# A change to a kernel

A Trainium2 kernel in Tile for eight cores. Each change is traced through the code before it is run; then its result is given, and at the end why.

## The inputs

From the reference program:

~~~python
kernel_name = 'mk_xattn_ffn_d1_seqx_r8_fcc498'
~~~

The reference program's inputs, by name, type and shape, before any split over the cores:

~~~text
x: bfloat16 [16, 128, 256]
ctx_512: bfloat16 [16, 128, 64]
L0_ffn_wg_router: bfloat16 [32, 256]
L0_ffn_w_gate: bfloat16 [32, 256, 176]
L0_ffn_w_up: bfloat16 [32, 256, 176]
L0_ffn_w_down: bfloat16 [32, 176, 256]
L0_ffn_ws_gate: bfloat16 [256, 352]
L0_ffn_ws_up: bfloat16 [256, 352]
L0_ffn_ws_down: bfloat16 [352, 256]
~~~

## The kernel

This version passes the check below.

~~~python
import numpy as np
import ml_dtypes
import concourse.bass as bass
import concourse.tile as tile
from concourse import mybir
from concourse.libnrt import get_dma_mask_from_physical, logical_to_physical_core_id, PhysicalAddress
_N_CORES = 8
BF = mybir.dt.bfloat16
F32 = mybir.dt.float32
ALU = mybir.AluOpType
ACTF = mybir.ActivationFunctionType
AX = mybir.AxisListType
NE = 32
CAP = 768.0
N_WARM = 18
IF_ENG = [mybir.EngineType.PE, mybir.EngineType.DVE, mybir.EngineType.Activation]
def input_shard_spec() -> dict[str, tuple]:
    return {
        "x": (("core_a", "core_b", "hbm"), None, None),
        "ctx_512": (("core_a", "core_b", "hbm"), None, None),
    }
def _const_table():
    p = np.arange(128)
    ident = np.eye(128)
    tri = (p[:, None] < p[None, :]).astype(np.float64)
    sel = np.zeros((128, 4, 128))
    for r in range(4):
        for q in range(128):
            sel[8 * r + q // 16, r, q] = 1.0
    cols = [ident, tri, sel.reshape(128, 512)]
    return np.concatenate(cols, axis=1).astype(ml_dtypes.bfloat16)
def _lt_table():
    t = np.zeros((8, 8, 128))
    for pid in range(8):
        t[pid, :pid, :] = 1.0
    return t.reshape(8, 1024).astype(ml_dtypes.bfloat16)
def kernel(tc: tile.TileContext, ins: dict, outs: list) -> None:
    nc = tc.nc
    out = outs[0]
    x, ctx = ins["x"], ins["ctx_512"]
    wr = ins["L0_ffn_wg_router"]
    wg, wu, wd = ins["L0_ffn_w_gate"], ins["L0_ffn_w_up"], ins["L0_ffn_w_down"]
    sg, su, sd = ins["L0_ffn_ws_gate"], ins["L0_ffn_ws_up"], ins["L0_ffn_ws_down"]
    ctab = nc.inline_tensor(_const_table(), name="ctab")
    ltab = nc.inline_tensor(_lt_table(), name="ltab")
    wt_dram = [nc.dram_tensor(f"wt_dram{b}", [NE, 128], BF) for b in range(2)]
    with (
        tc.sbuf_pool(name="const", bufs=1) as cp,
        tc.sbuf_pool(name="wts", bufs=1) as wp,
        tc.sbuf_pool(name="act", bufs=1) as ap,
        tc.sbuf_pool(name="rot", bufs=4) as rp,
        tc.psum_pool(name="ps", bufs=1) as pp,
    ):
        def order(insts):
            for prev, nxt in zip(insts, insts[1:]):
                tc.add_manual_dep(nxt.ins, prev.ins.name, mybir.DependencyInfo(
                    mybir.DependencyClass.NoSync, mybir.DependencyReason.DATA))
        def pa(shape, dt=F32):
            return pp.tile(shape, dt, tag="a", bufs=3, name="psa")
        def pm(shape, dt=F32):
            return pp.tile(shape, dt, tag="m", bufs=2, name="psm")
        qp = [ap.tile([128, 2, 4, 4, 32], BF, name=f"qp{b}") for b in range(2)]
        kp = ap.tile([128, 4, 4, 32], BF, name="kp")
        ones = cp.tile([128, 128], BF, name="ones")
        recv = [ap.tile([128, 7, 256], BF, name=f"recv{b}") for b in range(2)]
        vaug = ap.tile([128, 2, 8, 9], BF, name="vaug")
        warm = cp.tile([1, 1], F32, name="warm")
        mhalf = cp.tile([128, 1], F32, name="mhalf")
        nc.gpsimd.memset(mhalf[:], -0.5)
        nc.gpsimd.memset(kp[:], 0.0)
        nc.gpsimd.memset(vaug[:, :, :, 8:9], 1.0)
        nc.gpsimd.memset(kp[:, :, :, 8:9], 1.0)
        nc.vector.memset(warm[:], 0.0)
        nc.vector.memset(ones[:], 1.0)
        nc.vector.memset(qp[0][:], 0.0)
        nc.vector.memset(qp[1][:], 0.0)
        xs = ap.tile([128, 2, 256], BF, name="xs")
        nc.sync.dma_start(out=xs[:], in_=x[:, :, :].rearrange("b s e -> s b e"))
        cs = ap.tile([128, 2, 64], BF, name="cs")
        nc.scalar.dma_start(out=cs[:], in_=ctx[:, :, :].rearrange("b s e -> s b e"))
        ca = cp.tile([128, 128], BF, name="ca")
        nc.sync.dma_start(out=ca[:], in_=ctab[:, 0:128])
        nc.scalar.activation(warm[:], warm[:], ACTF.Exp)
        cb = cp.tile([128, 640], BF, name="cb")
        ident = ca[:, 0:128]
        tri = cb[:, 0:128]
        sel = cb[:, 128:640]
        wrs = cp.tile([NE, 256], BF, name="wrs")
        lt = cp.tile([1, 8, 128], BF, name="lt")
        pid = nc.sync.partition_id()
        wgt, wut = [], []
        for c in range(4):
            g_t = wp.tile([128, 8, 2, 176], BF, name=f"wg{c}")
            u_t = wp.tile([128, 8, 2, 176], BF, name=f"wu{c}")
            for h in range(2):
                lo = 8 * c + 4 * h
                for t_, w_ in ((g_t, wg), (u_t, wu)):
                    nc.sync.dma_start(
                        out=t_[:, 4 * h:4 * h + 4, :, :],
                        in_=w_[lo:lo + 4, :, :].rearrange("e (p k) f -> p e k f", k=2),
                    )
            wgt.append(g_t)
            wut.append(u_t)
            if c == 0:
                nc.sync.dma_start(out=cb[:], in_=ctab[:, 128:768])
                nc.sync.dma_start(out=wrs[:], in_=wr[:, :])
                nc.sync.dma_start(out=lt[:], in_=ltab[bass.ds(pid, 1), :].rearrange("o (r t) -> o r t", r=8))
        rgt = [wp.tile([128, 2, 3, 8, 16], BF, name=f"rg{c}") for c in range(4)]
        rut = [wp.tile([128, 2, 3, 8, 16], BF, name=f"ru{c}") for c in range(4)]
        sgt = wp.tile([128, 2, 384], BF, name="sgt")
        sut = wp.tile([128, 2, 384], BF, name="sut")
        sdt = wp.tile([128, 3, 256], BF, name="sdt")
        nc.sync.dma_start(out=sgt[:, :, 0:352], in_=sg[:, :].rearrange("(p k) f -> p k f", k=2))
        nc.sync.dma_start(out=sut[:, :, 0:352], in_=su[:, :].rearrange("(p k) f -> p k f", k=2))
        nc.sync.dma_start(out=sdt[:, 0:2, :], in_=sd[0:256, :].rearrange("(k p) d -> p k d", p=128))
        nc.sync.dma_start(out=sdt[0:96, 2, :], in_=sd[256:352, :])
        wdf = wp.tile([128, NE, 256], BF, name="wdf")
        wdr = wp.tile([128, 12, 256], BF, name="wdr")
        for c in range(4):
            nc.sync.dma_start(
                out=wdf[:, 8 * c:8 * c + 8, :],
                in_=wd[8 * c:8 * c + 8, 0:128, :].rearrange("e p d -> p e d"),
            )
        for e in range(NE):
            r, pc = divmod(e, 8)
            nc.sync.dma_start(
                out=wdr[16 * pc:16 * pc + 16, 3 * r:3 * r + 3, :],
                in_=wd[e, 128:176, :].rearrange("(j q) d -> q j d", j=3),
            )
        def bn(st, i, src):
            i_ = nc.vector.bn_stats(st[:, i, :], src)
            return i_
        def layernorm_stats(st, tag):
            mv = rp.tile([128, 2], F32, name="mv", tag=f"mv{tag}", bufs=2)
            ag0 = nc.vector.bn_aggr(mv[:], st[:])
            rs = rp.tile([128, 1], F32, name="rs", tag=f"rs{tag}", bufs=2)
            ve = rp.tile([128, 1], F32, name="ve", tag=f"ve{tag}", bufs=2)
            ag = nc.vector.tensor_scalar(ve[:], mv[:, 1:2], 1e-5, None, op0=ALU.add)
            pw = nc.gpsimd.tensor_tensor(rs[:], ve[:], mhalf[:], ALU.pow)
            return mv, rs, pw, ag
        ln1, bns = [], []
        for b in range(2):
            st = rp.tile([128, 1, 6], F32, name="st", tag="stq", bufs=2)
            bns.append(bn(st, 0, xs[:, b, :]))
            ln1.append(layernorm_stats(st, "q"))
        pool_seq = [ln1[0][2], ln1[1][2]]
        nc.scalar.copy(kp[:, :, :, 0:8], cs[:].rearrange("p b (j k d) -> p (b j) k d", j=2, k=4))
        nc.scalar.copy(vaug[:, :, :, 0:8], cs[:].rearrange("p b (k d) -> p b k d", k=8))
        sq = rp.tile([128, 16, 8], F32, name="sq", bufs=1)
        cv = cs[:].rearrange("p b (k d) -> p (b k) d", d=8)
        sq_i = nc.vector.tensor_tensor(sq[:], cv, cv, ALU.mult)
        kn = rp.tile([128, 16], F32, name="kn", bufs=1)
        kn_i = nc.vector.reduce_sum(kn[:], sq[:], axis=AX.X)
        kb = rp.tile([128, 16], BF, name="kb", bufs=1)
        kb_i = nc.vector.tensor_scalar(kb[:], kn[:], 110.0, None, op0=ALU.is_gt)
        kps = pm([128, 4, 128], BF)
        for i in range(4):
            nc.tensor.transpose(kps[:, i, :], kp[:, i].rearrange("p k d -> p (k d)"), ident)
        kT = ap.tile([128, 4, 128], BF, name="kT")
        nc.scalar.copy(kT[:], kps[:])
        fps = pm([1, 16])
        nc.tensor.matmul(fps[:], lhsT=ones[:, 0:1], rhs=kb[:], start=True, stop=True)
        flag = ap.tile([1, 1], mybir.dt.int32, name="flag")
        fl_i = nc.vector.tensor_reduce(flag[:], fps[:], axis=AX.X, op=ALU.max)
        qT = [[ap.tile([128, 4, 128], BF, name=f"qT{b}{j}") for j in range(2)] for b in range(2)]
        def q_transposes(b, ps):
            r_ = []
            for j in range(2):
                qps = ps([128, 4, 128], BF)
                for g in range(4):
                    nc.tensor.transpose(qps[:, g, :], qp[b][:, j, g].rearrange("p k d -> p (k d)"), ident)
                if j == 1 and b == 0:
                    nc.scalar.copy(qT[b][j][:], qps[:])
                else:
                    r_.append(nc.vector.tensor_copy(qT[b][j][:], qps[:]))
            return r_
        def subtract_max(b):
            for j in range(2):
                mxs = rp.tile([128, 4, 4], F32, name="mxs", bufs=2)
                for h in range(2):
                    S = pa([128, 2, 4, 128])
                    for k2 in range(2):
                        k = 2 * h + k2
                        for g in range(4):
                            nc.tensor.matmul(
                                S[:, k2, g, :], lhsT=qT[b][j][32 * k:32 * k + 8, g, :],
                                rhs=kT[32 * k:32 * k + 8, 2 * b + j, :], start=True, stop=True)
                    nc.vector.tensor_reduce(mxs[:, 2 * h:2 * h + 2, :], S[:], axis=AX.X, op=ALU.max)
                nc.vector.tensor_scalar(
                    qp[b][:, j, :, :, 8], mxs[:].rearrange("p k g -> p g k"), -1.0, None, op0=ALU.mult)
            q_transposes(b, pm)
        dve = [[], []]
        for b in range(2):
            for j in range(2):
                dve[b].append(nc.vector.tensor_scalar(
                    qp[b][:, j, :, :, 0:8],
                    xs[:, b, 128 * j:128 * j + 128].rearrange("p (k g d) -> p g k d", k=4, g=4),
                    ln1[b][0][:, 0:1], ln1[b][1][:], op0=ALU.subtract, op1=ALU.mult))
            if b == 0:
                dve[b] += q_transposes(b, pa)
                unsafe = nc.values_load(flag[0:1, 0:1], engines=IF_ENG, min_val=0, max_val=1)
            else:
                dve[b] += q_transposes(b, pm)
            with tc.If(unsafe > 0):
                subtract_max(b)
        order([bns[0], ln1[0][3], sq_i, bns[1], ln1[1][3]] + dve[0][0:2] + [kn_i, kb_i, dve[0][2], fl_i]
              + dve[1] + [nc.vector.memset(recv[b][:], 0.0) for b in range(2)])
        x1, xnT, los, ln2, dvs, t_is, av_is, warms = [], [], [], [], [], [], [], []
        for b in range(2):
            x1_ = ap.tile([128, 256], F32, name=f"x1_{b}")
            st = rp.tile([128, 2, 6], F32, name="st", tag="sth", bufs=2)
            dv = []
            for j in range(2):
                o = pm([128, 16, 9])
                for h in range(2):
                    t_ = pa([128, 2, 512])
                    for k2 in range(2):
                        k = 2 * h + k2
                        t_i = nc.tensor.matmul(
                            t_[:, k2, :], lhsT=kT[32 * k:32 * k + 9, 2 * b + j, :],
                            rhs=qT[b][j][32 * k:32 * k + 9].rearrange("p g s -> p (g s)"), start=True, stop=True)
                    t_is.append(t_i)
                    p_ = rp.tile([128, 8, 128], BF, name="p", tag="P", bufs=4)
                    last_exp = nc.scalar.activation(
                        p_[:].rearrange("p g s -> p (g s)"), t_[:].rearrange("p k s -> p (k s)"), ACTF.Exp,
                        scale=float(1.0 / np.sqrt(8.0)))
                    for i in range(8):
                        kk = 4 * j + 2 * h + i // 4
                        av_i = nc.tensor.matmul(o[:, 8 * h + i, :], lhsT=p_[:, i, :], rhs=vaug[:, b, kk, :], start=True, stop=True)
                    av_is.append(av_i)
                rc = rp.tile([128, 16, 1], F32, name="rc", bufs=2)
                cols = slice(128 * j, 128 * j + 128)
                dv.append(nc.vector.reciprocal(rc[:], o[:, :, 8:9]))
                at = rp.tile([128, 16, 8], F32, name="at", bufs=2)
                dv.append(nc.vector.tensor_tensor(at[:], o[:, :, 0:8], rc[:].to_broadcast([128, 16, 8]), ALU.mult))
                dv.append(nc.vector.tensor_tensor(
                    x1_[:, cols], at[:].rearrange("p h d -> p (h d)"), xs[:, b, cols], ALU.add))
                dv.append(bn(st, j, x1_[:, cols]))
            mv2, rs2, pw2, ag = layernorm_stats(st, "h")
            dv.append(ag)
            h_ = ap.tile([128, 256], BF, name=f"hi{b}")
            hi_i = nc.vector.tensor_scalar(h_[:], x1_[:], mv2[:, 0:1], rs2[:], op0=ALU.subtract, op1=ALU.mult)
            hps = pm([128, 8, 128], BF)
            for i in range(N_WARM if b == 0 else 0):
                warms.append(nc.tensor.transpose(hps[:, 2 + i % 6, :], ident, ident))
            for k in range(2):
                nc.tensor.transpose(hps[:, k, :], h_[:, k::2], ident)
            hT = ap.tile([128, 2, 128], BF, name=f"hT{b}")
            ht_i = nc.vector.tensor_copy(hT[:], hps[:, 0:2, :])
            xf = rp.tile([128, 256], F32, name="xf", bufs=2)
            xi = nc.gpsimd.tensor_scalar(xf[:], x1_[:], mv2[:, 0:1], rs2[:], op0=ALU.subtract, op1=ALU.mult)
            lo_ = rp.tile([128, 256], BF, name="lo", bufs=2)
            li = nc.gpsimd.tensor_tensor(lo_[:], xf[:], h_[:], ALU.subtract)
            x1.append(x1_)
            xnT.append(hT)
            los.append(lo_)
            ln2.append([pw2, xi, li])
            dvs.append((dv, hi_i, ht_i))
        order([av_is[3], warms[0]])
        order([t_is[5], warms[1]])
        order([warms[5], t_is[6], av_is[4], warms[6]])
        order([warms[11], t_is[7], av_is[5], warms[12]])
        def pack(c):
            for k in range(2):
                for d_, w_ in ((rgt[c], wgt[c]), (rut[c], wut[c])):
                    packs[c].append(nc.gpsimd.tensor_copy(d_[:, k], w_[:, :, k, 128:176].rearrange("p e (j q) -> p j e q", j=3)))
        packs = [[], [], [], []]
        for c in range(4):
            pack(c)
        order(pool_seq + packs[0] + ln2[0] + packs[1] + ln2[1] + packs[2] + packs[3])
        for t_ in (sgt, sut):
            nc.gpsimd.memset(t_[:, :, 352:384], 0.0)
        nc.gpsimd.memset(sdt[96:128, 2, :], 0.0)
        wrT = cp.tile([128, 2, NE], BF, name="wrT")
        wps = pm([128, 2, NE], BF)
        for k in range(2):
            nc.tensor.transpose(wps[:, k, :], wrs[:, k::2], ident[0:NE, 0:NE])
        wrt_i = nc.vector.tensor_copy(wrT[:], wps[:])
        masks, wgts = [], []
        NEG = -3.0e38
        def route(b):
            seq = []
            lps = pm([128, 2, 128], BF)
            for k in range(2):
                nc.tensor.transpose(lps[:, k, :], los[b][:, k::2], ident)
            loT = rp.tile([128, 2, 128], BF, name="loT", bufs=2)
            seq.append(nc.vector.tensor_copy(loT[:], lps[:]))
            lg = pm([128, NE])
            for i, src in enumerate((xnT[b], loT)):
                for k in range(2):
                    nc.tensor.matmul(lg[:], lhsT=src[:, k, :], rhs=wrT[:, k, :], start=(i + k == 0), stop=(i + k == 2))
            lc = rp.tile([128, NE + 2], F32, name="lc", bufs=2)
            nc.vector.memset(lc[:, NE:NE + 2], NEG)
            seq.append(nc.vector.tensor_copy(lc[:, 0:NE], lg[:]))
            m8 = rp.tile([128, 8], F32, name="m8", bufs=2)
            seq.append(nc.vector.max(m8[:], lc[:, 0:NE]))
            seq.append(nc.vector.memset(m8[:, 6:8], NEG))
            er = rp.tile([128, NE + 2], F32, name="er", bufs=2)
            seq.append(nc.vector.match_replace(er[:], m8[:], lc[:], -3.3e38))
            mk = ap.tile([128, NE], BF, name=f"mk{b}")
            seq.append(nc.vector.tensor_scalar(mk[:], er[:, 0:NE], -3.2e38, None, op0=ALU.is_lt))
            masks.append(mk)
            z = rp.tile([128, NE], F32, name="z", bufs=2)
            seq.append(nc.vector.tensor_scalar(z[:], lc[:, 0:NE], m8[:, 0:1], -1.0, op0=ALU.subtract, op1=ALU.add))
            sz = rp.tile([128, NE], F32, name="sz", bufs=2)
            si = nc.scalar.activation(sz[:], z[:], ACTF.Silu)
            order([last_exp, si])
            dz = rp.tile([128, NE], F32, name="dz", bufs=2)
            seq.append(nc.vector.tensor_tensor(dz[:], z[:], sz[:], ALU.subtract))
            seq.append(nc.vector.reciprocal(dz[:], dz[:]))
            ee = rp.tile([128, NE], F32, name="ee", bufs=2)
            seq.append(nc.vector.tensor_tensor(ee[:], sz[:], dz[:], ALU.mult))
            es = rp.tile([128, NE], F32, name="es", bufs=2)
            seq.append(nc.vector.tensor_tensor(es[:], ee[:], mk[:], ALU.mult))
            zz = rp.tile([128, 2], F32, name="zz", bufs=2)
            seq.append(nc.vector.reduce_sum(zz[:, 0:1], ee[:], axis=AX.X))
            seq.append(nc.vector.reduce_sum(zz[:, 1:2], es[:], axis=AX.X))
            den = rp.tile([128, 1], F32, name="den", bufs=2)
            seq.append(nc.vector.scalar_tensor_tensor(den[:], zz[:, 0:1], 1e-20, zz[:, 1:2], op0=ALU.mult, op1=ALU.add))
            rd = rp.tile([128, 1], F32, name="rd", bufs=2)
            seq.append(nc.vector.reciprocal(rd[:], den[:]))
            wt = ap.tile([128, NE], F32, name=f"wt{b}")
            seq.append(nc.vector.tensor_scalar(wt[:], es[:], rd[:], None, op0=ALU.mult))
            wgts.append(wt)
            return seq
        routes = [route(b) for b in range(2)]
        cps = pm([2, NE])
        for b in range(2):
            nc.tensor.matmul(cps[:], lhsT=ones[:, 0:2], rhs=masks[b][:], start=(b == 0), stop=(b == 1))
        cnt = ap.tile([2, NE], BF, name="cnt")
        cnt_i = nc.vector.tensor_copy(cnt[:], cps[:])
        allc = ap.tile([2, 8, NE], BF, name="allc")
        with tc.collective(replica_groups=[list(range(8))], shared_outs=[allc[:]], sems=1) as cc:
            inc = cc.remote_dma_broadcast_einops(allc[:], cnt[:], remote_sem=cc.sems[0], repeat="R p f -> S p R f")
            cc.wait_inc(cc.sems[0], inc, acquire=[allc[:]])
        tall = [ap.tile([128, 44, 128], BF, name=f"tall{b}") for b in range(2)]
        shh = [ap.tile([128, 3, 128], BF, name=f"shh{b}") for b in range(2)]
        def glu(b, n, gw, uw, dst):
            gu = pa([128, 2, 4, 128])
            g_, u_ = gu[:, 0], gu[:, 1]
            for i in range(n):
                for k in range(2):
                    nc.tensor.matmul(g_[:, i, :], lhsT=gw(i, k), rhs=xnT[b][:, k, :], start=(k == 0), stop=(k == 1))
            for i in range(n):
                for k in range(2):
                    nc.tensor.matmul(u_[:, i, :], lhsT=uw(i, k), rhs=xnT[b][:, k, :], start=(k == 0), stop=(k == 1))
            s_ = rp.tile([128, 4, 128], BF, name="s", tag="silu", bufs=4)
            si = nc.scalar.activation(s_[:, 0:n, :], g_[:, 0:n, :], ACTF.Silu)
            order([last_exp, si])
            return nc.vector.tensor_tensor(dst, s_[:, 0:n, :], u_[:, 0:n, :], ALU.mult)
        def gate_up(b):
            tm = []
            for c in range(4):
                for h in range(2):
                    tm.append(glu(b, 4,
                        lambda i, k: wgt[c][:, 4 * h + i, k, 0:128],
                        lambda i, k: wut[c][:, 4 * h + i, k, 0:128],
                        tall[b][:, 11 * c + 4 * h:11 * c + 4 * h + 4, :]))
                tm.append(glu(b, 3,
                    lambda i, k: rgt[c][:, k, i].rearrange("p e q -> p (e q)"),
                    lambda i, k: rut[c][:, k, i].rearrange("p e q -> p (e q)"),
                    tall[b][:, 11 * c + 8:11 * c + 11, :]))
            tm.append(glu(b, 3,
                lambda i, k: sgt[:, k, 128 * i:128 * i + 128],
                lambda i, k: sut[:, k, 128 * i:128 * i + 128],
                shh[b][:, :, :]))
            return tm
        tm = gate_up(0)
        r0, r1 = routes
        order(dvs[0][0] + [dvs[0][1], dvs[0][2]] + dvs[1][0] + tm[0:1] + [dvs[1][1]] + tm[1:2]
              + [dvs[1][2], wrt_i] + r0[0:1] + tm[2:3] + r0[1:7] + tm[3:4] + r1[0:1] + tm[4:5] + r1[1:7] + tm[5:6]
              + [cnt_i] + r0[7:11] + tm[6:7] + r0[11:] + r1[7:9] + tm[7:8] + r1[9:] + tm[8:])
        wbc, wrm = [], []
        for b in range(2):
            pos = pm([128, NE])
            nc.tensor.matmul(pos[:], lhsT=tri, rhs=masks[b][:], start=True, stop=False)
            if b == 1:
                nc.tensor.matmul(pos[:], lhsT=ones, rhs=masks[0][:], start=False, stop=False)
            for r in range(8):
                nc.tensor.matmul(pos[:], lhsT=lt[0:1, r, :], rhs=allc[0:1, r, :], start=False, stop=(r == 7))
            wm = rp.tile([128, NE], BF, name="wm", bufs=2)
            nc.vector.scalar_tensor_tensor(wm[:], pos[:], CAP - 0.5, wgts[b][:], op0=ALU.is_lt, op1=ALU.mult)
            wtp = pm([NE, 128], BF)
            nc.tensor.transpose(wtp[:], wm[:], ident)
            wT = rp.tile([NE, 128], BF, name="wT", bufs=2)
            nc.vector.tensor_copy(wT[:], wtp[:])
            nc.sync.dma_start(out=wt_dram[b][:, :], in_=wT[:])
            rps = pm([128, 4, 128])
            for r in range(4):
                nc.tensor.matmul(rps[:, r, :], lhsT=sel[0:NE, 128 * r:128 * r + 128], rhs=wT[:], start=True, stop=True)
            wr_ = ap.tile([128, 4, 128], BF, name=f"wrm{b}")
            nc.scalar.copy(wr_[:], rps[:])
            wb_ = ap.tile([128, NE, 128], BF, name=f"wbc{b}")
            nc.sync.dma_start(
                out=wb_[:].rearrange("p e t -> p (e t)"),
                in_=wt_dram[b][:, :].rearrange("e t -> (e t)").unsqueeze(0).to_broadcast([128, NE * 128]),
            )
            wbc.append(wb_)
            wrm.append(wr_)
        last_glu = gate_up(1)[-1]
        def down(b):
            y = pm([128, 256])
            for i in range(3):
                nc.tensor.matmul(y[:], lhsT=shh[b][:, i, :], rhs=sdt[:, i, :], start=(i == 0), stop=False)
            for c in range(4):
                t0 = 11 * c
                hh = rp.tile([128, 11, 128], BF, name="hh", bufs=3)
                h0 = nc.vector.tensor_tensor(hh[:, 0:8, :], tall[b][:, t0:t0 + 8, :], wbc[b][:, 8 * c:8 * c + 8, :], ALU.mult)
                h1 = nc.vector.tensor_tensor(
                    hh[:, 8:11, :], tall[b][:, t0 + 8:t0 + 11, :],
                    wrm[b][:, c:c + 1, :].to_broadcast([128, 3, 128]), ALU.mult)
                order([last_glu, h0])
                order([last_glu, h1])
                for i in range(11):
                    rhs = wdf[:, 8 * c + i, :] if i < 8 else wdr[:, 3 * c + i - 8, :]
                    nc.tensor.matmul(y[:], lhsT=hh[:, i, :], rhs=rhs, start=False, stop=(c == 3 and i == 10))
            f_ = ap.tile([128, 256], BF, name=f"fin{b}")
            nc.vector.tensor_tensor(f_[:], y[:], x1[b][:], ALU.add)
            return f_
        N_ENG = 16
        with tc.collective(replica_groups=[list(range(8))], shared_outs=[recv[0][:], recv[1][:]], sems=2) as oc:
            fins = []
            for b in range(2):
                f_ = down(b)
                fins.append(f_)
                nc.sync.dma_start(out=out[b, :, :], in_=f_[:])
                for arm in tc.SwitchCoreId([mybir.EngineType.Pool], n=128):
                    rank = arm.logical % 8
                    root_log = arm.logical - rank
                    if rank != 0:
                        dst = PhysicalAddress.from_phys(logical_to_physical_core_id(root_log))
                        mask = get_dma_mask_from_physical(arm.pa.phys, dst.phys)
                        oc.remote_dma(recv[b][:, rank - 1, :], f_[:], remote_sem=oc.sems[b],
                                      pid=dst.pnc, routing_id=dst.rid, dma_engine_mask=mask)
                    else:
                        oc.wait_entry_barrier(synchronizes=[recv[b][:]])
                        tot = sum(
                            get_dma_mask_from_physical(logical_to_physical_core_id(root_log + r), arm.pa.phys).bit_count()
                            for r in range(1, 8))
                        oc.wait_inc(oc.sems[b], tot, acquire=[recv[b][:]])
                nc.sync.dma_start(
                    out=out[2:16, :, :].rearrange("(r q) s d -> s r q d", q=2)[:, :, b, :],
                    in_=recv[b][:],
                )
~~~

## The check

Each version is built for the chip and then run in the instruction-level simulator with its race detector on. The run must end, and the outputs must be finite and agree with the reference within bounds. A version can fail by a data race, a semaphore race, a deadlock, NaN or inf, wrong values, a read of memory that it has not written, or a refusal by the build. The simulator fills memory that was never written with NaN and refuses most reads of bytes that still belong to an earlier tile. Tile gives a tile its slot at its first write; tiles of one tag take their slots in the order in which the code first writes them, while other ready work may be reordered; a deadlock over slots is found when the kernel is built.

## Change 1, to the kernel above

~~~diff
--- before.py
+++ after.py
@@ -12,7 +12,7 @@
 AX = mybir.AxisListType
 NE = 32
 CAP = 768.0
-N_WARM = 18
+N_WARM = 14
 IF_ENG = [mybir.EngineType.PE, mybir.EngineType.DVE, mybir.EngineType.Activation]
 def input_shard_spec() -> dict[str, tuple]:
     return {
@@ -163,18 +163,23 @@
         flag = ap.tile([1, 1], mybir.dt.int32, name="flag")
         fl_i = nc.vector.tensor_reduce(flag[:], fps[:], axis=AX.X, op=ALU.max)
         qT = [[ap.tile([128, 4, 128], BF, name=f"qT{b}{j}") for j in range(2)] for b in range(2)]
-        def q_transposes(b, ps):
+        def queries(b):
+            return [nc.vector.tensor_scalar(
+                qp[b][:, j, :, :, 0:8],
+                xs[:, b, 128 * j:128 * j + 128].rearrange("p (k g d) -> p g k d", k=4, g=4),
+                ln1[b][0][:, 0:1], ln1[b][1][:], op0=ALU.subtract, op1=ALU.mult) for j in range(2)]
+        def q_transposes(b, dst, ps):
             r_ = []
             for j in range(2):
                 qps = ps([128, 4, 128], BF)
                 for g in range(4):
                     nc.tensor.transpose(qps[:, g, :], qp[b][:, j, g].rearrange("p k d -> p (k d)"), ident)
                 if j == 1 and b == 0:
-                    nc.scalar.copy(qT[b][j][:], qps[:])
+                    nc.scalar.copy(dst[j][:], qps[:])
                 else:
-                    r_.append(nc.vector.tensor_copy(qT[b][j][:], qps[:]))
+                    r_.append(nc.vector.tensor_copy(dst[j][:], qps[:]))
             return r_
-        def subtract_max(b):
+        def subtract_max(b, src):
             for j in range(2):
                 mxs = rp.tile([128, 4, 4], F32, name="mxs", bufs=2)
                 for h in range(2):
@@ -183,33 +188,29 @@
                         k = 2 * h + k2
                         for g in range(4):
                             nc.tensor.matmul(
-                                S[:, k2, g, :], lhsT=qT[b][j][32 * k:32 * k + 8, g, :],
+                                S[:, k2, g, :], lhsT=src[j][32 * k:32 * k + 8, g, :],
                                 rhs=kT[32 * k:32 * k + 8, 2 * b + j, :], start=True, stop=True)
                     nc.vector.tensor_reduce(mxs[:, 2 * h:2 * h + 2, :], S[:], axis=AX.X, op=ALU.max)
                 nc.vector.tensor_scalar(
                     qp[b][:, j, :, :, 8], mxs[:].rearrange("p k g -> p g k"), -1.0, None, op0=ALU.mult)
-            q_transposes(b, pm)
-        dve = [[], []]
-        for b in range(2):
-            for j in range(2):
-                dve[b].append(nc.vector.tensor_scalar(
-                    qp[b][:, j, :, :, 0:8],
-                    xs[:, b, 128 * j:128 * j + 128].rearrange("p (k g d) -> p g k d", k=4, g=4),
-                    ln1[b][0][:, 0:1], ln1[b][1][:], op0=ALU.subtract, op1=ALU.mult))
-            if b == 0:
-                dve[b] += q_transposes(b, pa)
-                unsafe = nc.values_load(flag[0:1, 0:1], engines=IF_ENG, min_val=0, max_val=1)
-            else:
-                dve[b] += q_transposes(b, pm)
-            with tc.If(unsafe > 0):
-                subtract_max(b)
-        order([bns[0], ln1[0][3], sq_i, bns[1], ln1[1][3]] + dve[0][0:2] + [kn_i, kb_i, dve[0][2], fl_i]
-              + dve[1] + [nc.vector.memset(recv[b][:], 0.0) for b in range(2)])
+        dve = queries(0) + q_transposes(0, qT[0], pa)
+        unsafe = nc.values_load(flag[0:1, 0:1], engines=IF_ENG, min_val=0, max_val=1)
+        with tc.If(unsafe > 0):
+            subtract_max(0, qT[0])
+            q_transposes(0, qT[0], pm)
+            queries(1)
+            tmp = [rp.tile([128, 4, 128], BF, name=f"tmp{j}", bufs=1) for j in range(2)]
+            q_transposes(1, tmp, pm)
+            subtract_max(1, tmp)
+        order([bns[0], ln1[0][3], sq_i, bns[1], ln1[1][3]] + dve[0:2] + [kn_i, kb_i, dve[2], fl_i])
         x1, xnT, los, ln2, dvs, t_is, av_is, warms = [], [], [], [], [], [], [], []
         for b in range(2):
             x1_ = ap.tile([128, 256], F32, name=f"x1_{b}")
             st = rp.tile([128, 2, 6], F32, name="st", tag="sth", bufs=2)
             dv = []
+            if b == 0:
+                dq = queries(1) + q_transposes(1, qT[1], pm)
+                order(dq + [nc.vector.memset(recv[i][:], 0.0) for i in range(2)])
             for j in range(2):
                 o = pm([128, 16, 9])
                 for h in range(2):
@@ -256,10 +257,8 @@
             los.append(lo_)
             ln2.append([pw2, xi, li])
             dvs.append((dv, hi_i, ht_i))
-        order([av_is[3], warms[0]])
-        order([t_is[5], warms[1]])
-        order([warms[5], t_is[6], av_is[4], warms[6]])
-        order([warms[11], t_is[7], av_is[5], warms[12]])
+        order([av_is[3], t_is[6], warms[0]])
+        order([warms[6], t_is[7], warms[7]])
         def pack(c):
             for k in range(2):
                 for d_, w_ in ((rgt[c], wgt[c]), (rut[c], wut[c])):
~~~

### Trace

1. Hunks in diff order.
 - `N_WARM` goes from 18 to 14, so `warms` has indices 0 to 13, all into `hps` of b=0 (tag "m").
 - `queries(b)` is split out, and `q_transposes` takes `dst`. It touches `qp[b]`, one PSUM tile per j, and `dst[j]`.
 - `subtract_max(b, src)` reads `src[j]` and no longer ends with transposes.
 - Two If blocks become one. It holds the b=0 fix, a provisional set of b=1 queries, and new tiles `tmp0` and `tmp1` (128x4x128 bf16, 1024 bytes per partition each).
 - The first `order` list stops at `fl_i`.
 - `dq` and the two `recv` memsets move into the b=0 trip of the attention loop.
 - Four `order` lines about `warms` become two.

2. Indices of the first order list. `dve = queries(0) + q_transposes(0, qT[0], pa)`. `queries` gives two instructions. `q_transposes(0, ...)` appends only the j=0 vector copy, since j=1 takes `nc.scalar.copy`. `dve` therefore has length 3, and `dve[0:2]` and `dve[2]` name the queries and the copy. All members are vector instructions in a feasible order: `kn_i` needs `sq_i`, `fl_i` needs `kb_i` through the `fps` matmul, and `dve[2]` needs only b=0 data. No edge runs backwards.

3. Does the If branch use an engine without the register? `engines=IF_ENG` lists PE, DVE and Activation. The branch has PE matmuls and transposes, vector reduces and copies, and one scalar copy at b=0, j=1. `queries(1)` runs on `nc.vector`. Its `ln1[1][1]` is written by the Pool `pow` before the branch, so the branch only waits on it. No Pool or SP instruction falls inside.

4. Values when the branch is taken, b=0. `subtract_max(0, qT[0])` reads rows 32k to 32k+7 of the query transposes and writes `qp[0][..., 8]`; `q_transposes(0, qT[0], pm)` then rewrites `qT[0]`. Attention uses rows 32k to 32k+8, and `kp[:, :, :, 8:9]` is 1.0, so row 8 adds minus the maximum. For b=1, `queries(1)` writes columns 0:8, `tmp[j]` gets the transposes, and `subtract_max(1, tmp)` writes `qp[1][..., 8]`. After the branch `dq` writes columns 0:8 again with equal values and transposes into `qT[1]`, so column 8 goes along.

5. Values when it is not taken. `qp[1]` is zero from `nc.vector.memset(qp[1][:], 0.0)`, columns 0:8 come from `dq`, and column 8 is 0. `qT[1][0]` and `qT[1][1]` are both written by `q_transposes(1, qT[1], pm)`. `tmp` is read only inside the branch, after its write there, so a skipped branch leaves no unwritten read.

6. Could `tmp0` and `tmp1` share one slot with `bufs=1`? Then the write of `tmp1` would wait for `tmp0`, whose last read in `subtract_max(1, tmp)` comes later. The same form stands in `qT = [[ap.tile(..., name=f"qT{b}{j}") ...` from a pool with `bufs=1`, where all four live together; `recv` and `rgt` too. Distinct names, where no `tag=` is given, thus yield distinct slots, and the question closes on those lines.

7. Space. The growth is 2 KiB. The large items are about 84 KiB of weights, 67 KiB of act tiles, 5 KiB of constants and some 30 KiB of rotating tiles, under 190 KiB against about 208. PSUM tags are unchanged: "a" 3 x 2 banks and "m" 2 x 1 bank, eight in all.

8. Slots inside the branch. Tag "m" gets four tiles in sequence: qps(0,0), qps(0,1), then two for `tmp`. Each is freed by its copy on ACT or DVE inside the branch. Tag "a" gets eight S tiles on three slots, each freed by its `tensor_reduce`; the old branch already turned four S tiles over three slots. `mxs` has four tiles on two slots, freed by the multiply by -1.0. No tile has to outlive two successors.

9. Tag "m" after the branch. First writes come in the order qps10, qps11, o(0,0), o(0,1), hps(0), o(1,0), o(1,1), hps(1). o(0,0) needs qps10 freed by a `dq` copy. Does any edge put `dq` behind `dvs[0]`? The only edges on `dq` lead to the `recv` memsets, so none does.

10. The `warms` edges are the likeliest cycle. `order([av_is[3], t_is[6], warms[0]])` delays the first write of hps(0) until t_is[6], the last score matmul of b=1, j=1, h=0. By tag order o(1,0) is first written after warms[0], so av_is[4] follows t_is[6]. Does t_is[6] need av_is[4]? Tile t6 has tag "a" with three slots, so it needs one of t3 to t5 freed; t3 is freed by exp 3. exp 3 writes the fourth P tile, on a free slot. t_is[6] also waits for av_is[3], which needs exp 3 and o(0,1). No path comes back.

11. `order([warms[6], t_is[7], warms[7]])`. t7 needs t4 freed by exp 4. exp 4 writes the fifth P tile, which needs p0 freed by av_is[0], on o(0,0). It does not need av_is[4]. t4 reads `qT[1][0]` from `dq`. Later, exp 5, 6 and 7 need av_is[1], [2] and [3], all issued before t_is[6] or independent of it. t_is[7] is reachable, then warms[7] to warms[13].

12. The real transposes into `hps[:, 0:2]` may queue behind warms[13], hence `ht_i` of b=0 behind t_is[7]. The vector list puts `dvs[1][0]` after that `ht_i`. t_is[7] needs no `dvs[1]` instruction, by step 11. o(1,0) takes the slot of o(0,1), freed by `dvs[0][0]`, which precedes `ht_i`; o(1,1) may take that of hps(0), freed by `ht_i`. All progress. Warm writes fill slices 2 to 7 and `ht_i` reads only 0:2.

13. The moved memsets. `recv` is still cleared by DVE, before `wait_entry_barrier(synchronizes=[recv[b][:]])`. Engine and barrier stay, so no new unordered pair arises. PE and readers of one PSUM tile keep Tile's semaphores; the added edges are NoSync between instructions of one engine only.

14. Weighing. No certain fault was found. The riskiest new access is the provisional write of `qp[1]` and `tmp` in the branch, followed by the rewrite in `dq`; it is closed by `dq = queries(1) + q_transposes(1, qT[1], pm)`, which runs on either path before any read of `qT[1]`. Remaining doubt lies in how the builder schedules the larger branch and the warm-up edges. The forecast is a pass.

Verdict before the run: it passes the check (chance of passing: 86 in 100).

### Result

The version passed the check.

## Why change 1 passed

A near version deadlocked:

~~~text
concourse.bass_interp.DeadlockException: Deadlock detected!
Core 0, ins I-477, InstMatmult from kernel.py::246 deadlocked waiting for instruction I-530, InstMatmult from kernel.py::230 to start in instruction I-477
Core 0, ins I-478, InstMatmult from kernel.py::246 deadlocked waiting for instruction I-477, InstMatmult from kernel.py::246 to start in instruction I-478
Core 0, ins I-479, InstMatmult from kernel.py::246 deadlocked waiting for instruction I-477, InstMatmult from kernel.py::246 to start in instruction I-479
Core 0, ins I-481, InstMatmult from kernel.py::246 deadlocked waiting for instruction I-478, InstMatmult from kernels/tile_own_e
~~~

From that version to this one:

~~~diff
--- before.py
+++ after.py
@@ -209,5 +209,5 @@
             st = rp.tile([128, 2, 6], F32, name="st", tag="sth", bufs=2)
             dv = []
-            if b == 1:
+            if b == 0:
                 dq = queries(1) + q_transposes(1, qT[1], pm)
                 order(dq + [nc.vector.memset(recv[i][:], 0.0) for i in range(2)])
@@ -258,6 +258,6 @@
             ln2.append([pw2, xi, li])
             dvs.append((dv, hi_i, ht_i))
-        order([av_is[3], t_is[6], av_is[4], warms[0]])
-        order([warms[6], t_is[7], av_is[5], warms[7]])
+        order([av_is[3], t_is[6], warms[0]])
+        order([warms[6], t_is[7], warms[7]])
         def pack(c):
             for k in range(2):
~~~

The easiest place to break was the tie between the warm-up transposes and b=1 attention. `hps` of b=0 and `o` of b=1 share tag "m". Tiles of one tag are first written in code order, so `warms[0]`, the first write of `hps`, must precede the first write of o(1,0), and so also `av_is[4]`, the last of the eight matmuls into the first half of that tile.

The near version had `order([av_is[3], t_is[6], av_is[4], warms[0]])`, which asks for the reverse. That is a cycle found at build time. Its message fits. The gap between `kernel.py::246` and `kernel.py::230` is 16 lines, the printed distance from the `av_i` matmul to the `warms` transpose. I-477, likely `warms[0]`, waits for I-530, likely `av_is[4]`.

It also had `if b == 1:` around `dq`, so the `qps` tiles of b=1 came after `hps` in tag "m". `t_is[6]` reads `qT[1][1]`, filled from them, yet had to precede `warms[0]`. By the code this is a second cycle; the message, as far as it is printed, shows only the first, and neither half was run alone.

Here `if b == 0:` puts those tiles before o(0,0), and `order([av_is[3], t_is[6], warms[0]])` drops `av_is[4]`. `t_is[6]` then waits for `dq`, `av_is[3]` and, through the three slots of tag "a", exp 3 and the earlier score tiles; none of these waits for `warms[0]`. The deciding slot rule is the check's own text.

On a chip. No chip run of this version is shown, and a pass in the simulator leaves that open.

The trace in hindsight. The forecast was right. Steps 9 and 10 decided it: the recounted tag "m" order, and `t_is[6]` shown free of `av_is[4]`.

Step 9 is false where it says "The only edges on `dq` lead to the `recv` memsets": `order(dq + ...)` chains six instructions by five edges, three inside `dq`, one into the first memset, one between the memsets. The conclusion stands, since those three follow the code's order.

Step 14 named the `qp[1]` and `tmp` rewrite as the riskiest access. The near version broke on the `warms` edges, and by the code the place of `dq` was a second cycle; steps 9 to 12 had closed both for this version.

The pass settles the doubt about the warm-up edges. It does not show which way the `If` went.

To carry over. When an ordering edge is added before the first write of a PSUM tile, check that nothing placed ahead of it writes, or depends on, a tile of the same tag that the code writes later. Moving a producer such as `dq` past that tile needs the same recount.
